# A change to a kernel

A Trainium2 kernel in raw Bass for eight cores. Each change is traced through the code before it is run; then its result is given, and at the end why.

## The inputs

From the reference program:

~~~python
kernel_name = 'mk_decoder_preln_d2_seqx_r4_fc1d6d'
~~~

The reference program's inputs, by name, type and shape, before any split over the cores:

~~~text
x: float32 [4, 512, 512]
ctx_1024: float32 [4, 512, 256]
L0_attn_weight_qkv: float32 [768, 512]
L0_attn_weight_proj: float32 [512, 512]
L0_xattn_Wq: float32 [128, 256]
L0_xattn_bq: float32 [128]
L0_xattn_Wk: float32 [128, 256]
L0_xattn_bk: float32 [128]
L0_ffn_w_gate: float32 [512, 2048]
L0_ffn_w_up: float32 [512, 2048]
L0_ffn_w_down: float32 [2048, 512]
L1_attn_Wq_down: float32 [384, 512]
L1_attn_q_ln_g: float32 [384]
L1_attn_q_ln_b: float32 [384]
L1_attn_Wq_up: float32 [3072, 384]
L1_attn_bq_up: float32 [3072]
L1_attn_Wkv_down: float32 [192, 512]
L1_attn_kv_ln_g: float32 [128]
L1_attn_kv_ln_b: float32 [128]
L1_attn_Wkv_up: float32 [4096, 128]
L1_attn_bkv_up: float32 [4096]
L1_attn_Wo: float32 [512, 2048]
L1_xattn_in_proj_w: float32 [512, 256]
L1_xattn_conv_w: float32 [512, 1, 4]
L1_xattn_conv_b: float32 [512]
L1_xattn_x_proj_w: float32 [48, 512]
L1_xattn_dt_proj_w: float32 [512, 16]
L1_xattn_dt_proj_b: float32 [512]
L1_xattn_A_log: float32 [512, 16]
L1_xattn_D: float32 [512]
L1_ffn_w1: float32 [1408, 512]
L1_ffn_w2: float32 [1408, 512]
L1_ffn_w3: float32 [512, 1408]
~~~

## The kernel

This version passes the check below. Parts that the changes do not touch are left out, as marked.

~~~python
from contextlib import ExitStack
import concourse.bass as bass
from concourse import mybir
F32 = mybir.dt.float32
F32R = mybir.dt.float32r
BF16 = mybir.dt.bfloat16
ALU = mybir.AluOpType
ACT = mybir.ActivationFunctionType
AX_X = mybir.AxisListType.X
NCORES = 8
P = 128
NB = 4
NT = 512
NP = NT // P
# ... lines 15 to 98 left out
def stage_early(nc, g):
    with ExitStack() as ctx:
# ... lines 101 to 104 left out
        s = dict(f.s, **sems("att0", "ident_load small_load x_load0 x_load1 x_load2 load0 load1 aw_load0 aw_load1 aw_load2 wo_load aw_hi aw_lo_a aw_lo_b power norm "
                             "xt_ps hi lo q_ps q_in kv_ps kv_in prod dot mx sub ex sm rc probs pv sum1 att "
                             "at_ps at_in o_ps x_add t_load0 t_load1 t_load2 t_load3 t_sum"))
        cs = sems("cross", "stats var eps rstd nmr norm xt_ps in o_ps x_add")
# ... lines 109 to 121 left out
        at = sb("att0_at", [P, KD, P])
# ... lines 123 to 175 left out
        with nc.Block() as block:
# ... lines 177 to 410 left out
            def _(dve):
# ... lines 412 to 505 left out
                for p in range(NP + 3):
                    queries, end, second, mlp = parts(p)
                    more = p + 1 < NP
                    if second:
                        stats1_of(0, p - 2, s["x_add"])
                    if mlp:
                        stats1_of(1, p - 3, cs["x_add"])
# ... lines 513 to 551 left out
                    if second:
                        dve.wait_ge(cs["o_ps"], p - 1)
                        dve.tensor_tensor(g.X[:, p - 2], g.X[:, p - 2], op[:], ALU.add).then_inc(cs["x_add"], 1)
# ... lines 555 to 567 left out
                    if end:
                        dve.wait_ge(s["o_ps"], p)
                        dve.tensor_tensor(g.X[:, p - 1], g.X[:, p - 1], op[:], ALU.add).then_inc(s["x_add"], 1)
# ... lines 571 to 573 left out
            def _(pe):
# ... lines 575 to 652 left out
                for p in range(NP + 3):
# ... lines 654 to 681 left out
                    if second:
                        pe.wait_ge(cs["in"], p - 1)
                        pe.wait_ge(s["x_add"], p - 1)
# ... lines 685 to 702 left out
                    if end:
                        pe.wait_ge(s["at_in"], p)
                        if second:
                            pe.wait_ge(cs["x_add"], p - 1)
# ... lines 707 to 719 left out
def stage_ffn0(nc, g):
    with ExitStack() as ctx:
        sb, ps, sems = tensors(nc, ctx)
        s = sems("ffn0", "wg_hi wg_lo wd_load0 wd_load1 wd_hi wd_lo gu_ps sg h a cm t1 t2 hs h_hi h_lo down o_ps x_add exp ln soft sum dt du input "
# ... lines 724 to 755 left out
        with nc.Block() as block:
# ... lines 757 to 870 left out
            def _(dve):
# ... lines 872 to 965 left out
                for t in range(NP):
                    dve.wait_ge(s["o_ps"], t + 1)
                    dve.tensor_tensor(g.X[:, t], g.X[:, t], op[t][:], ALU.add).then_inc(s["x_add"], 1)
                    d = g.down
                    dve.wait_ge(s["x_add"], t + 1)
# ... lines 971 to 1179 left out
                    pe.wait_ge(s["norm"], t + 1)
                    if t >= 2:
                        pe.wait_ge(s["lo"], t - 1)
                    for c in range(KD):
                        last = pe.transpose(tp[t % 2][:, c * P:(c + 1) * P], xn[:, t, c * P:(c + 1) * P], g.ident[:])
                    last.then_inc(s["xt"], 1)
                pe.wait_ge(s["w_lo_a"], KD // 2)
                pe.wait_ge(s["w_lo_b"], KD // 2)
                for t in range(NP):
                    pe.wait_ge(s["lo"], t + 1)
                    if t >= 2:
                        pe.wait_ge(s["d_in"], t - 1)
                    for bank, at, n in ((cp, 0, QL), (kp, QL, QK - QL)):
                        for k in range(KD):
                            last = mm3(pe, bank[t % 2][:, 0:n], [xt[:, h, k, cols(t)] for h in range(2)],
                                       [w[:, h, k * QK + at:k * QK + at + n] for h in range(2)], k == 0, k == KD - 1)
                    last.then_inc(s["d_ps"], 1)
                def turn_latents(half):
                    tiles = range(half * NOWN, (half + 1) * NOWN)
                    pe.wait_ge(s["norm2"], 2 * (tiles[-1] + 1))
                    for c in range(NCH):
                        if half:
                            pe.wait_ge(s["t_hi0"], c + 1)
                        for t in tiles:
                            last = pe.transpose(up[c][:, cols(t)], down[:, t, c * P:(c + 1) * P], g.ident[:])
                        last.then_inc(s["t_ps"], 1)
                turn_latents(0)
                pe.wait_ge(s["d_in"], NP - 1)
                for t in range(NP):
                    pe.wait_ge(s["kr"], 5 * t + 5)
                    last = pe.transpose(up[NCH][:, cols(t)], kr[:, t].rearrange("p a d -> p (a d)"), g.ident[:])
                last.then_inc(s["kr_ps"], 1)
                turn_latents(1)
def pair_load(sp, g, piece, r):
    at, size = W1_PIECES[piece]
    if r:
        sp.wait_ge(g.s[f"{piece}_lo"], W1_CHUNKS[piece] * r)
    sp.dma_start(g.raw[piece][:], g.dram["pair_w"][r, :, at:at + size]).then_inc(g.s[f"{piece}_load"], 16)
def pair_chunk(g, piece, r, h, k):
    at, size = W1_PIECES[piece]
    n = size // W1_CHUNKS[piece]
    return g.pair_w[:, r % 2, h, at + k * n:at + (k + 1) * n], g.raw[piece][:, k * n:(k + 1) * n]
def pair_hi(act, g, piece, r, k):
    out, raw = pair_chunk(g, piece, r, 0, k)
    act.wait_ge(g.s[f"{piece}_load"], 16 * (r + 1))
    act.copy(out, raw).then_inc(g.s[f"{piece}_hi"], 1)
def pair_lo(pool, g, piece, r, k):
    out, raw = pair_chunk(g, piece, r, 1, k)
    pool.wait_ge(g.s[f"{piece}_hi"], W1_CHUNKS[piece] * r + k + 1)
    lo_part(pool, out, raw, pair_chunk(g, piece, r, 0, k)[0]).then_inc(g.s[f"{piece}_lo"], 1)
def latent_heads(nc, g, s):
    with ExitStack() as ctx:
        def sb(name, shape, dt=F32):
            return ctx.enter_context(nc.sbuf_tensor(name, shape, dt))
        def ps(name, shape, dt=F32):
            return ctx.enter_context(nc.psum_tensor(name, shape, dt))
        U = 2
        rope, a_all = g.rope, g.a_all
        qn = sb("pair_qn", [P, 2, 2, NT], F32R)
        kn = sb("pair_kn", [P, 2, 2, NT], F32R)
        qr, swapped, rot = (sb(f"pair_{n}", [P, NT]) for n in ("qr", "qr_swapped", "rot"))
        qr_hi = sb("pair_qr_hi", [P, NT], F32R)
        qr1 = sb("pair_qr1", [P, 2, U, NT], F32R)
        qr2 = sb("pair_qr2", [P, 2, NT], F32R)
        v = sb("pair_v", [P, NP, 2 * DV])
        pr_ = sb("pair_probs", [P, NP, NT])
        pt = sb("pair_pt", [P, NP, NT])
        ot = sb("pair_ot", [P, 3, 2, NT], F32R)
        nmax, psum_, prec = (sb(f"pair_{n}", [P, NP]) for n in ("nmax", "psum", "prec"))
        loaded = sb("silu_loaded", [P, 1])
        AHEAD, NSTEP = CT, CT * NS
        NROW = 3
        rows_b, rows_c = sb("scan_rows_b", [P, NROW, NT]), sb("scan_rows_c", [P, NROW, HALF])
        da = sb("scan_da", [P, 2, NT])
        st = sb("scan_state", [P, 3, NT])
        sc = [ps(f"pair_s{k}", [P, NT]) for k in range(2)]
        tb = [ps(f"pair_t{k}", [P, NT]) for k in range(2)]
        gb = [ps(f"pair_g{k}", [P, NT]) for k in range(2)]
        ob = [ps(f"pair_o{k}", [P, NT]) for k in range(2)]
        KVO, OO = W1_PIECES["kv"][0], W1_PIECES["o"][0]
# ... lines 1260 to 1268 stand in the diff
            if at == 0:
                return [("v", 0, r), ("v", 1, r)]
# ... lines 1271 to 1277 stand in the diff
        FIRST = [("qr", 0, 0), ("kn", 0, 0), ("qn", 0, 0), ("kn", 1, 0), ("qn", 1, 0)]
        FILLS = FIRST + [f for r in range(PAIRS) for at in range(U * NP) for f in fills_of(r, at)]
        SPLIT = [f for f in FILLS if f[0] != "qr"]
        place = {f: n for n, f in enumerate(FILLS)}
        split_place = {f: n for n, f in enumerate(SPLIT)}
        low_place = {f: n for n, f in enumerate(f for f in SPLIT if f[0] != "v")}
        slot = lambda r, u: 2 if u else r % 2
        norm_sem = (s["norm_dve"], s["norm_act"])
        def target(kind, u):
            if kind == "v":
                return v[:, 2 * u:2 * u + 2, :]
            return (qn if kind == "qn" else kn)[:, u]
        def bank(f):
            b = gb[place[f] % 2]
            return b[:].rearrange("p (t d) -> p t d", t=2) if f[0] == "v" else b[:]
        def bias(r, c):
            return g.bias[:, r, c:c + 1]
        def bias_of(r, kind, u):
            return bias(r, {"qn": 0, "kn": 3}[kind] + u)
        def W(r, h, at, n):
            return g.pair_w[:, r % 2, h, at:at + n]
        with nc.Block() as block:
            @block.sync
            def _(sp):
                def load_rows(n):
                    if n >= NROW:
                        sp.wait_ge(s["dbu"], CT * (n - NROW + 1))
                        sp.wait_ge(s["z"], CT * (n - NROW + 1))
                    sp.dma_start(rows_b[:, n % NROW], g.bc_dram[n:n + 1].to_broadcast([P, NT])).then_inc(rows_load[n % NROW], 16)
                    sp.dma_start(rows_c[:, n % NROW], g.bc_dram[NS + n:NS + n + 1, HALF:].to_broadcast([P, HALF])).then_inc(rows_load[n % NROW], 16)
                def rotary(r):
                    half = DR // 2
                    sp.wait_ge(s["qr_in"], r + 1)
                    if r:
                        sp.wait_ge(s["rot"], r)
                    for k in range(2 * U):
                        sp.dma_start(swapped[k * half:(k + 1) * half], qr[(k ^ 1) * half:((k ^ 1) + 1) * half]).then_inc(s["qr_swap"], 16)
                    sp.wait_ge(s["qr_hi"], r + 1)
                    if r >= 2:
                        sp.wait_ge(s["s_ps"], U * NP * (r - 1))
                    for u in range(U):
                        for k in range(2):
                            sp.dma_start(qr1[k * DR:(k + 1) * DR, r % 2, u].bitcast(F32),
                                         qr_hi[u * DR:(u + 1) * DR].bitcast(F32)).then_inc(s["qr_dup"], 16)
                load_rows(0)
                load_rows(1)
                for piece in ("q", "kv"):
                    pair_load(sp, g, piece, 1)
                rotary(0)
                for piece in ("q", "kv"):
                    pair_load(sp, g, piece, 2)
                for r in range(PAIRS):
                    if r + 1 < PAIRS:
                        load_rows(2 * r + 2)
                        rotary(r + 1)
                        pair_load(sp, g, "o", r + 1)
                        load_rows(2 * r + 3)
                    if r + 3 < PAIRS:
                        for piece in ("kv", "q"):
                            pair_load(sp, g, piece, r + 3)
            @block.gpsimd
            def _(pool):
                def dbu(m):
                    n, ct = m // CT, m % CT
                    if ct == 0:
                        pool.wait_ge(rows_load[n % NROW], 32 * (n // NROW + 1))
                    if m >= 3:
                        pool.wait_ge(s["y"], m - 2)
                    pool.tensor_tensor(st[:, m % 3], g.u[:, ct], rows_b[:, n % NROW], ALU.mult).then_inc(s["dbu"], 1)
                def gate_rstd(tok):
                    rstd_of(pool, g, s, tok + 1, g.gate_mv[:, tok, 1:2], g.gate_rstd[:, tok:tok + 1])
                def step(m):
                    n, ct = m // CT, m % CT
                    if m + 1 < NSTEP:
                        dbu(m + 1)
                    own = st[:, m % 3, HALF:]
                    pool.wait_ge(s["scan"], m + 1)
                    pool.tensor_tensor(own, own, rows_c[:, n % NROW], ALU.mult).then_inc(s["z"], 1)
                    pool.wait_ge(s["z"], m + 1)
                    pool.tensor_tensor(g.y[:, ct], g.y[:, ct], own, ALU.add).then_inc(s["y"], 1)
# ... lines 1358 to 1375 left out
            def _(act):
# ... lines 1377 to 1382 left out
                def fill(f):
                    kind, u, r = f
                    act.wait_ge(s["f_ps"], place[f] + 1)
                    if kind == "qr":
# ... lines 1387 to 1391 left out
                    if kind == "v":
                        last = act.copy(target(kind, u), bank(f))
                    else:
                        last = act.activation(target(kind, u)[:, 0], bank(f), ACT.Identity, bias=bias_of(r, kind, u))
# ... lines 1396 to 1464 left out
            def _(dve):
# ... lines 1466 to 1482 left out
                def fill(f):
                    kind, u, r = f
                    if kind in ("qr", "v"):
                        return
                    dve.wait_ge(s["f_hi"], split_place[f] + 1)
                    out, hi = target(kind, u)[:, 1], target(kind, u)[:, 0]
                    dve.scalar_tensor_tensor(out=out, in0=bank(f), scalar=bias_of(r, kind, u), in1=hi.bitcast(F32),
                                             op0=ALU.add, op1=ALU.subtract).then_inc(s["f_lo"], 1)
# ... lines 1491 to 1503 left out
                def add(r, tok, out):
                    dve.wait_ge(s["w_ps"], NP * r + tok + 1)
                    if r:
                        dve.wait_ge(s["x_add"], NP * r)
                    dve.tensor_tensor(g.X[:, tok], g.X[:, tok], out[:], ALU.add).then_inc(s["x_add"], 1)
# ... lines 1509 to 1511 left out
                    dve.tensor_tensor_scan(st[:, n % 3], da[:, n % 2], st[:, n % 3], 0.0, ALU.mult, ALU.add).then_inc(s["scan"], 1)
                rotate_a(0)
                for n, f in enumerate(FIRST):
                    fill(f)
                    if n == 0:
                        scan(0)
                    if n == 3:
                        rotate_b(0)
                        scan(1)
                    if n == 4:
                        rotate_lo(0)
                        scan(2)
                for q in range(NP):
                    maximum(q, q)
                    if q:
                        normalise(q - 1, 0, q - 1)
                normalise(NP - 1, 0, NP - 1)
                scan(3)
                for r in range(PAIRS):
                    more_pairs = r + 1 < PAIRS
                    for u in range(U):
                        more = more_pairs or u < U - 1
                        for q in range(NP):
                            n = NP * (U * r + u) + q
                            at = NP * u + q
                            if r and at in add_at:
                                tok = add_at[at]
                                add(r - 1, tok, ob[out_bank[tok]])
                            if more:
                                maximum(n + NP, q)
                            if more:
                                scan(n + AHEAD)
                            if more and q:
                                normalise(n + NP - 1, (u + 1) % U, q - 1)
                            if q == 0 and r + u:
                                output(*divmod(U * r + u - 1, U))
                            if more_pairs:
                                if at == 1:
                                    rotate_a(r + 1)
                                    rotate_b(r + 1)
                                if at == 2:
                                    rotate_lo(r + 1)
                            for f in fills_of(r, at):
                                fill(f)
                        if more:
                            normalise(NP * (U * r + u + 2) - 1, (u + 1) % U, NP - 1)
                output(PAIRS - 1, U - 1)
                for tok in range(NP):
                    add(PAIRS - 1, tok, last_bank[tok])
                    dve.wait_ge(s["x_add"], NP * (PAIRS - 1) + tok + 1)
                    dve.bn_stats(g.gate_stats[:, tok, :], g.X[:, tok]).then_inc(s["stats"], 1)
                    dve.wait_ge(s["stats"], tok + 1)
                    dve.bn_aggr(g.gate_mv[:, tok, :], g.gate_stats[:, tok, :]).then_inc(s["var"], 1)
            @block.tensor
            def _(pe):
                def fill(f):
                    kind, u, r = f
                    if place[f] >= 2:
                        before = FILLS[place[f] - 2]
                        if before[0] == "qr":
                            pe.wait_ge(s["qr_in"], before[2] + 1)
                        elif before[0] == "v":
                            pe.wait_ge(s["f_hi"], split_place[before] + 1)
                        else:
                            pe.wait_ge(s["f_lo"], low_place[before] + 1)
                    piece = "q" if kind[0] == "q" else "kv"
                    pe.wait_ge(s[f"{piece}_lo"], W1_CHUNKS[piece] * (r + 1))
                    out = gb[place[f] % 2]
                    if kind == "v":
                        for half in range(2):
                            tok = (2 * u + half) * P
                            last = mm3(pe, out[:, half * 2 * DV:(half + 1) * 2 * DV], [g.ckv[:, h, tok:tok + P] for h in range(2)],
                                       [W(r, h, KVO + 2 * DN, 2 * DV) for h in range(2)])
                    elif kind == "kn":
                        last = mm3(pe, out[:], [W(r, h, KVO + u * DN, DN) for h in range(2)], [g.ckv[:, h] for h in range(2)])
                    else:
                        at = {"qn": u, "qr": 2}[kind] * P
                        for k in range(KQ):
                            last = mm3(pe, out[:], [W(r, h, k * 3 * P + at, P) for h in range(2)],
                                       [g.cq[:, h, k] for h in range(2)], k == 0, k == KQ - 1)
# ... lines 1592 to 1598 stand in the diff
                    if n >= 2:
                        pe.wait_ge(s["exp"], n - 1)
                    cols = slice(q * P, (q + 1) * P)
                    mm3(pe, sc[q % 2][:], [qn[:, u, h, cols] for h in range(2)], [kn[:, u, h] for h in range(2)], True, False)
                    pe.matmul(sc[q % 2][:], qr1[:, r % 2, u, cols], g.kr[:], start=False, stop=False)
                    pe.matmul(sc[q % 2][:], qr2[:, r % 2, cols], g.kr_of[u][:], start=False, stop=True).then_inc(s["s_ps"], 1)
                def project(r, tok, out, heads=range(U)):
                    if tok == 0:
                        pe.wait_ge(s["ot_lo"], U * r + heads[-1] + 1)
                        pe.wait_ge(s["o_lo"], W1_CHUNKS["o"] * (r + 1))
                    cols = slice(tok * P, (tok + 1) * P)
                    for u in heads:
                        last = mm3(pe, out[:], [ot[:, slot(r, u), h, cols] for h in range(2)],
                                   [W(r, h, OO + u * D, D) for h in range(2)], u == 0, u == U - 1)
                    if heads[-1] == U - 1:
                        last.then_inc(s["w_ps"], 1)
                def weighted(r, u, half):
                    h0 = U * r + u
                    pe.wait_ge(s["pt_in"], NP * h0 + 2 * half + 2)
                    if half == 0:
# ... lines 1619 to 1626 stand in the diff
                    if half:
                        done.then_inc(s["o_ps"], 1)
                for f in FIRST:
                    fill(f)
                for q in range(NP):
                    scores(0, 0, q)
                for r in range(PAIRS):
                    more_pairs = r + 1 < PAIRS
                    for u in range(U):
                        for q in range(NP):
                            n = NP * (U * r + u) + q
                            pe.wait_ge(norm_sem[u], NP * r + q + 1)
                            if n >= 2:
                                pe.wait_ge(s["pt_in"], n - 1)
                            for k in range(NP):
                                turned = pe.transpose(tb[q % 2][:, k * P:(k + 1) * P], pr_[:, q, k * P:(k + 1) * P], g.ident[:])
                            turned.then_inc(s["t_ps2"], 1)
                            if more_pairs or u < U - 1:
                                scores(r + (u + 1) // U, (u + 1) % U, q)
                            at = NP * u + q
                            if q == 0 and r + u:
                                weighted(*divmod(U * r + u - 1, U), 1)
                            for f in fills_of(r, at):
# ... lines 1650 to 1659 stand in the diff
                            if u and q and not more_pairs:
                                for tok in ((0,), (1, 2), (3,))[q - 1]:
                                    project(r, tok, last_bank[tok], [0])
                weighted(PAIRS - 1, U - 1, 1)
                for tok in range(NP):
                    project(PAIRS - 1, tok, last_bank[tok], [U - 1])
def stage_latent1(nc, g, down):
    with ExitStack() as ctx:
        sb, ps, sems = tensors(nc, ctx)
        s1 = sems("down", "load norm xt hi lo w_hi w_lo_a w_lo_b d_ps d_in stats var eps rstd norm2 t_ps t_mul0 t_mul1 t_hi0 t_hi1 kv_mul1 kv_hi1 t_lo gb kr kr_ps kr_hi kr_lo")
        g.s = sems("pair", "c_load a_exp consts q_load q_hi q_lo kv_load kv_hi kv_lo o_load o_hi o_lo rows0 rows1 rows2 dbu da scan z y f_ps f_hi f_lo "
                           "qr_in qr_swap rot1 rot2 rot qr_hi qr_lo qr_dup s_ps nmax exp prec norm_dve norm_act t_ps2 pt_in o_ps ot_hi ot_lo w_ps x_add stats var eps rstd")
        g.raw = {piece: sb(f"pair_raw_{piece}", [P, size]) for piece, (_, size) in W1_PIECES.items()}
        g.pair_w = sb("pair_w", [P, 2, 2, WPAIR], F32R)
        g.bias = sb("pair_bias", [P, PAIRS, 7])
        g.rope = sb("pair_rope", [P, 2, NT])
        g.a_all = sb("scan_a_all", [P, CT, NS])
        g.cq = sb("latent_cq", [P, 2, KQ, NT], F32R)
        g.ckv = sb("latent_ckv", [P, 2, NT], F32R)
        g.kr = sb("latent_kr", [P, NT], F32R)
        g.kr_of = [sb(f"latent_kr_of{u}", [P, NT], F32R) for u in range(2)]
        latent_down(nc, g, s1)
        down.close()
        latent_heads(nc, g, g.s)
def stage_last(nc, g):
    with ExitStack() as ctx:
        sb, ps, sems = tensors(nc, ctx)
        gs = sems("gate", "norm silu gated t_ps x_add")
        s = sems("ffn1", "stats var eps rstd idb a_step xq t_ps t_in g_ps u_ps sg h hmax b_step hq1 hq ht_ps ht_in o_ps x_out")
        NTILE = NOWN
        wq = sb("wq", [P, 3, KD * FF1], BF16)
        gate = sb("gate_xn", [P, NP, HALF])
        stats, mv = sb("ffn1_stats", [P, NTILE, 6]), sb("ffn1_mv", [P, NTILE, 2])
        rstd = sb("ffn1_rstd", [P, NTILE])
        idb = sb("ffn1_idb", [P, P], BF16)
        xn = sb("ffn1_xn", [P, D])
        xq = sb("ffn1_xq", [P, D], BF16)
        xt = sb("ffn1_xt", [P, KD, P], BF16)
        xm, xr, xs = (sb(f"ffn1_{n}", [P, NTILE]) for n in ("xm", "xr", "xs"))
        sizes = [(0, NT), (NT, NT), (2 * NT, FF1 - 2 * NT)]
        NBANK = len(sizes)
        hb, hm, hr, hs = sb("ffn1_hb", [P, NBANK]), *(sb(f"ffn1_{n}", [P, 1]) for n in ("hm", "hr", "hs"))
        dq = sb("ffn1_dq", [P, NTILE, 2])
        dq3 = sb("ffn1_dq3", [P, NTILE])
        sg = sb("ffn1_sg", [P, FF1])
        h = sb("ffn1_h", [P, FF1])
        hq = sb("ffn1_hq", [P, FF1], BF16)
        ht = sb("ffn1_ht", [P, KF1, P], BF16)
        gp, up = ([ps(f"ffn1_{n}{k}", [P, NT]) for k in range(NBANK)] for n in "gu")
        tp = ps("ffn1_t", [P, 2 * NT], BF16)
        op = ps("ffn1_o", [P, NT])
        turned_y = up[0:NOWN]
        mean, X = g.mean, g.X
        NA, NBS = 5, 4
        HA = 8
        HB = KF1 - HA
        with nc.Block() as block:
            @block.sync
            def _(sp):
                for n in range(3):
                    sp.dma_start(wq[:, n], g.wq_dram[n]).then_inc(g.wq_load[n], 16)
                for t in range(NTILE):
                    sp.wait_ge(s["x_out"], t + 1)
                    sp.dma_start(g.out[:, t, :], X[:, t, :]).then_inc(g.stored, 16)
                sp.wait_ge(g.stored, 16 * NTILE)
            @block.scalar
            def _(act):
                for ct in range(CT):
                    act.wait_ge(gs["norm"], ct + 1)
                    act.activation(gate[:, ct], gate[:, ct], ACT.Silu).then_inc(gs["silu"], 1)
                act.copy(idb[:], g.ident[:]).then_inc(s["idb"], 1)
                def x_in(t):
                    act.wait_ge(s["t_ps"], t + 1)
                    if t:
                        act.wait_ge(s["u_ps"], NBANK * t)
                    act.copy(xt[:], tp[:, HB * P:(HB + KD) * P].rearrange("p (c t) -> p c t", c=KD)).then_inc(s["t_in"], 1)
                def silu(t):
                    for b, (a, size) in enumerate(sizes):
                        act.wait_ge(s["g_ps"], NBANK * t + b + 1)
                        if t:
# ... lines 1740 to 1759 left out
            def _(dve):
# ... lines 1761 to 1766 left out
                def x_add(t):
                    dve.wait_ge(gs["t_ps"], t + 1)
                    dve.tensor_tensor(X[:, t, :], X[:, t, :], turned_y[t][:], ALU.add).then_inc(gs["x_add"], 1)
                def x_stats(t):
                    dve.wait_ge(gs["x_add"], t + 1)
# ... lines 1772 to 1821 left out
                x_add(0)
                x_stats(0)
                x_add(1)
# ... lines 1825 to 1835 left out
            def _(pe):
# ... lines 1837 to 1863 left out
                def up_(t):
                    if t == 0:
                        pe.wait_ge(gs["x_add"], NOWN)
# ... lines 1867 to 2012 left out
def kernel(**inputs):
# ... lines 2014 to 2019 left out
    drams = {k[3:]: nc.dram_tensor(k, t.shape, mybir.dt.from_np(t.dtype), kind="ExternalInput").ap() for k, t in maps[0].items()}
    drams["out"] = nc.dram_tensor("out_dram", (HALF, D), F32, kind="ExternalOutput").ap()
# ... lines 2022 to 2024 left out
    for core in range(NCORES):
# ... lines 2026 to 2028 left out
~~~

## The check

Each version is built for the chip and then run in the instruction-level simulator with its race detector on. The run must end, and the outputs must be finite and agree with the reference within bounds. A version can fail by a data race, a semaphore race, a deadlock, NaN or inf, wrong values, a read of memory that it has not written, or a refusal by the build. The simulator fills memory that was never written with NaN and refuses most reads of bytes that still belong to an earlier tile.

## Change 1, to the kernel above

~~~diff
--- before.py
+++ after.py
@@ -1260,9 +1260,9 @@
         rows_load = (s["rows0"], s["rows1"], s["rows2"])
         DUP, SWAP = 16 * 2 * U, 16 * 2 * U
         split_at = {1: ("q", 0), 2: ("kv", 0), 3: ("q", 1), 4: ("q", 2)}
-        project_at = {1: 0, 2: 1, 4: 2, 5: 3}
-        add_at = {2: 0, 3: 1, 5: 2, 6: 3}
-        out_bank = (1, 0, 1, 0)
+        project_at = {1: 0, 3: 1, 4: 2, 5: 3}
+        add_at = {2: 0, 4: 1, 5: 2, 6: 3}
+        out_bank = (1, 1, 0, 1)
         last_bank = gb + sc
         def fills_of(r, at):
             more = r + 1 < PAIRS
@@ -1271,7 +1271,7 @@
             if at == 1 and r == 0:
                 return [("qr", 0, 1)]
             if at in (2, 3, 5, 6) and more:
-                return [(("kn", "qn")[at in (3, 6)], at // NP, r + 1)]
+                return [(("qn", "kn")[at in (3, 6)], at // NP, r + 1)]
             if at == 7 and r + 2 < PAIRS:
                 return [("qr", 0, r + 2)]
             return []
@@ -1592,7 +1592,7 @@
                     last.then_inc(s["f_ps"], 1)
                 def scores(r, u, q):
                     if q == 0:
-                        pe.wait_ge(s["f_lo"], low_place["qn", u, r] + 1)
+                        pe.wait_ge(s["f_lo"], max(low_place[kind, u, r] for kind in ("qn", "kn")) + 1)
                         pe.wait_ge(s["qr_dup"], DUP * (r + 1))
                         pe.wait_ge(s["qr_lo"], r + 1)
                     n = NP * (U * r + u) + q
@@ -1619,8 +1619,8 @@
                         pe.wait_ge(s["f_hi"], split_place["v", 1, r] + 1)
                         if h0:
                             pe.wait_ge(s["ot_lo"], h0)
-                        if r:
-                            pe.wait_ge(s["x_add"], NP * (r - 1) + (4 if u else 2))
+                        if r and u:
+                            pe.wait_ge(s["x_add"], NP * (r - 1) + 3)
                     cols = slice(half * HALF, (half + 1) * HALF)
                     for k in range(NP):
                         done = pe.matmul(ob[0][:, cols], v[:, k, u * DV:(u + 1) * DV], pt[:, k, cols], start=k == 0, stop=k == NP - 1)
@@ -1650,10 +1650,12 @@
                                 fill(f)
                             if r and at in project_at:
                                 tok = project_at[at]
-                                if tok >= 2:
-                                    pe.wait_ge(s["x_add"], NP * (r - 1) + tok - 1)
-                                if tok == 3:
+                                if tok == 2:
                                     pe.wait_ge(s["ot_lo"], U * r + 1)
+                                else:
+                                    before = {0: NP * (r - 1), 1: NP * (r - 1) + 1, 3: NP * (r - 1) + 2}[tok]
+                                    if before:
+                                        pe.wait_ge(s["x_add"], before)
                                 project(r - 1, tok, ob[out_bank[tok]])
                             if q == NP - 1:
                                 weighted(r, u, 0)
~~~

### Trace

1. Hunks in order.
   - Hunk 1: `project_at` moves tok 1 from at=2 to at=3. `add_at` moves tok 1 from 3 to 4. `out_bank` becomes (1,1,0,1), so banks ob[0] and ob[1] get other owners.
   - Hunk 2: `fills_of` swaps qn and kn at at=2,3,5,6, changing FILLS and `low_place`.
   - Hunk 3: `scores` waits on the later of the qn and kn places in `f_lo`.
   - Hunk 4: `weighted` waits on `x_add` only for u=1, with +3.
   - Hunk 5: the waits before `project` change (`x_add`, `ot_lo`).

2. Fill order. With NP=4, at=2 gives ("qn",0,r+1), at=3 ("kn",0,r+1), at=5 ("qn",1,r+1) and at=6 ("kn",1,r+1). Each fill occurs once and `at // NP` still gives u. PE, DVE, `place`, `split_place` and `low_place` all derive from the same list. The parity `gb[place[f] % 2]` keeps its positions. Reuse of a gb bank is guarded by `before = FILLS[place[f] - 2]`, which picks the wait by kind: for the qr at at=7, before is qn u=1 and the wait is on its `f_lo`; v0 waits on kn u=1; v1 waits on `qr_in`. The bank guard follows the swap.

3. Are the weights there when qn comes first? The q fill waits `s["q_lo"] >= W1_CHUNKS*(r+1)` with its own r. The qr fill for the same pair was issued earlier (at=1 of r=0, or at=7 two pairs back) and needed the same count, so no new stall arises. kn waits on `kv_lo` for its pair. The splits of pair r+2 fill slot r%2, while these fills read slot (r+1)%2, so their positions do not meet. The waits of ACT on the weight slot are in lines left out; the v fills of pair r at at=0 remain the last users of its kv slot, and the last q user moves earlier.

4. Can a fill overwrite qn or kn still read by scores? scores(r,0,0..3) are issued at at=4..7 of r-1 (before the loop for r=0). The fills of u=0 for r+1 come at at=2,3 of r. scores(r,1,*) are issued at at=0..3 and the fills of u=1 come at at=5,6. ACT writes `target` only after `f_ps`, incremented by a later PE matmul; the Trainium skill's TensorE page states that MATMULs start and complete in program order. Both kinds are therefore free when written.

5. Do scores see both operands? For r=0, FIRST gives low places kn0=0, qn0=1, kn1=2, qn1=3, so scores(0,0,0) waits for 2 and scores(0,1,0) for 4, as before. For r+1, the new max is kn, at at=3 (u=0) or at=6 (u=1). The first reader is scores(r+1,0,0) at at=4, or scores(r+1,1,0) at at=0 of the next pair, so PE has already issued both fills. `f_lo` is incremented by the DVE fill in list order, each after `f_hi` reaches `split_place[f] + 1`. Waiting for qn alone would have missed kn; the max line covers it.

6. Bank ob[1], taking r=1, with x_add=0 at the start. tok 0 at at=1: before=0, so no wait, and no project has touched ob[1] yet. DVE adds tok 0 at at=2, x_add=1. tok 1 at at=3 waits x_add>=1, so the read of tok 0 has ended. DVE adds it at at=4, x_add=2. tok 3 at at=5 waits x_add>=2. DVE adds tok 2 at at=5 (3) and tok 3 at at=6 (4). For r=2, tok 0 waits x_add>=4, which is tok 3 of the previous round; tok 1 waits 5 and tok 3 waits 6. The dictionary has keys 0, 1, 3 and tok 2 takes the other branch, so no key is missing.

7. Bank ob[0], middle trip r=2, PE order. At at=0 weighted(1,1,1) finishes. At at=3, after project tok 1 into ob[1], weighted(2,0,0) waits ot_lo>=4, meaning output(1,1) has read ob[0]. Is the dropped `x_add` wait for u=0 needed? The last project in ob[0] was tok 2 in iteration 1 at at=4. At at=7 of that iteration weighted(1,1,0) waits x_add>=NP*0+3=3, tok 2's add, and PE passed it long before. The removed wait is not needed.

8. At at=4 weighted(2,0,1) completes the head and raises `o_ps`. Project tok 2 then writes ob[0], starting a new group over output(2,0)'s data: its wait is ot_lo>=U*r+1=5, which is output(2,0). Does ot_lo cover the hi read also? The output bodies are left out; the `weighted` wait `ot_lo >= h0` protects the same bank against the same readers. DVE adds tok 2 at at=5, x_add=4+3=7. weighted(2,1,0) at at=7 waits x_add>=4+3=7 and ot_lo>=5. The count matches tok 2 exactly. Last trip, r=PAIRS-1: weighted(r,1,1) after the loop follows the half-0 waits, and the final projections use gb and sc, not ob.

9. DVE's adds against PE's projects: `add` waits w_ps>=NP*(r-1)+tok+1 (its r being r-1). w_ps rises at PE at=1,3,4,5; the adds stand at 2,4,5,6, each one step later. DVE reads only the bank named by `out_bank[tok]`, and PE writes the other bank meanwhile: at at=4 DVE reads ob[1] (tok 1) while weighted writes ob[0]; at at=5 DVE reads ob[0] (tok 2) while PE writes ob[1]. No same-bank overlap is left unguarded.

10. Deadlock over the earlier `ot_lo` wait? PE now stops at at=4 until output(r,0) ends, where it used to stop at at=5. On DVE at at=4 the order is add tok 1 (needs w_ps from PE at=3), maximum (needs scores(r+1,0,0), issued earlier in PE's at=4), scan, then `if q == 0 and r + u: output(...)` (needs `o_ps`, raised just before by weighted). Nothing there needs PE's at=5 in printed lines. At DVE's at=3 the kn fill needs `f_ps` from PE at=3, issued before that step's project. ACT's place for its hi part is in lines left out; were it behind a copy of at=5's transposes there would be a cycle, but no printed line shows that.

11. Does at=3 cycle? PE tok 1 waits for DVE's add tok 0 at DVE's at=2, which needs w_ps from PE at=1 only. Among DVE's items before it, the fills at at=0 are v and skipped, and rotate_a(r+1), rotate_b(r+1) at at=1 draw on qr fills already issued. PE at=5 waits for DVE's add at at=4, which precedes everything needing PE's at=5. Both close.

12. Other readers: ot slots. project(r-1) reads slots (r-1)%2 and 2; output(r,0) writes slot r%2, and slot 2 is rewritten only after weighted(r,1,1), which follows at=5's last project. The o weights of slot (r-1)%2 are last read at at=5 as earlier, and w_ps still rises in tok order, so a wait on its full count keeps its meaning.

13. Weighing: no new operand kinds or memory appear, and every moved bank use has a matching count. The riskiest new access is project tok 2 into ob[0] at at=4, closed by `pe.wait_ge(s["ot_lo"], U * r + 1)` before it and x_add +3 after it. The remaining doubt is a cycle through the unseen ACT order at at=4. The forecast is that the version passes.

Verdict before the run: it passes the check (chance of passing: 82 in 100).

### Result

The version passed the check. It also gave the right result on a Trainium2 chip.

## Why change 1 passed

A near version failed with a data race:

~~~text
RaceCondition: Single-core race (core 0)
READ(pair_kn) without proper synchronization with prior op WRITE(pair_kn) which is Activation instruction #296, but this READ is only synchronized with Activation instructions through #295.
Prior Instruction I-4255 : ACT Activation wait:S[pair_f_ps]>=10 out=[dt.float32r@pair_kn_set:[[2048, 128], [1, 512]]] in=[dt.float32@pair_g1_set:[[512, 128], [1, 512]], dt.float32@pair_bias_set+10:[[56, 128], [1, 1]], 1, 0] func=ActivationFunctionType.Identity  update:S[pair_f_hi]++1
[cut]
~~~

From that version to this one:

~~~diff
--- before.py
+++ after.py
@@ -1593,5 +1593,5 @@
                 def scores(r, u, q):
                     if q == 0:
-                        pe.wait_ge(s["f_lo"], low_place["qn", u, r] + 1)
+                        pe.wait_ge(s["f_lo"], max(low_place[kind, u, r] for kind in ("qn", "kn")) + 1)
                         pe.wait_ge(s["qr_dup"], DUP * (r + 1))
                         pe.wait_ge(s["qr_lo"], r + 1)
~~~

The swap in `fills_of` could most easily have broken `scores`. Once `kn` is filled after `qn`, a wait on the `qn` place no longer covers `kn`.

Counting FILLS, `("kn", 0, 1)` has place 9, and its low place is 5. `("qn", 0, 1)` has place 8 and low place 4.

The near version waited `low_place["qn", u, r] + 1` = 5 for r=1, u=0. That count is reached when DVE has finished the `qn` fill. The `max(...)` line raises the wait to 6. DVE adds that count only after waiting on `f_hi` for the same `kn` fill, so ACT's hi write and DVE's lo write are both done.

The near run's message fits. Its unordered write waits `S[pair_f_ps]>=10`, which is `place[f] + 1` for place 9. It reads `pair_g1` (9 % 2 = 1) and bias offset 10 = 7 + 3, the `kn`, u=0 bias of r=1. The message names the read only by `pair_kn`; it is likely the first `mm3` of `scores(1, 0, 0)`.

In the order before the change, `qn` came last, so the `qn` place covered both; FIRST still has that order for r=0. The rule comes from the code: a count on an in-order fill semaphore covers only fills up to that place.

The trace in hindsight. The forecast was right. Step 5 decided it: `Waiting for qn alone would have missed kn; the max line covers it` is what the near version's run shows. The bank counts recount correctly: for r=2 the `x_add` waits are 4, 5, 6 and 7, and the `ot_lo` waits are 4 and 5.

Steps 3, 8, 10 and 12 leaned partly on left-out lines: which pair the splits serve, the `output` bodies and ACT's order. The pass settles the doubt in step 10, since the run ended without a cycle, and the one in step 8 as far as the race detector sees. The chip run also gave the right result.

The trace named the `ob[0]` access as the riskiest; the near run instead shows the `kn` read of step 5 as the place one line kept right.

To carry over. When a change reorders producers that share one in-order counting semaphore, recompute every consumer's wait as the largest place among all the operands it reads, for a later trip as well as for the first.
